# A change to a kernel

A Trainium2 kernel in raw Bass. Each change is traced through the code before it is run; then its result is given, and at the end why.

## The inputs

From the reference program:

~~~python
kernel_name = 'mk_decoder_preln_d1_seqx_r4_9d57a5'
~~~

The reference program's inputs, by name, type and shape:

~~~text
x: float32 [8, 256, 1024]
ctx_4096: float32 [8, 256, 1024]
L0_attn_Win: float32 [128, 1024]
L0_attn_bin: float32 [128]
L0_attn_ln1_w: float32 [4, 128]
L0_attn_ln1_b: float32 [4, 128]
L0_attn_phz_re: float32 [4, 128]
L0_attn_phz_im: float32 [4, 128]
L0_attn_lc_re: float32 [4, 128]
L0_attn_lc_im: float32 [4, 128]
L0_attn_sc_lin: float32 [4, 128]
L0_attn_ln2_w: float32 [4, 128]
L0_attn_ln2_b: float32 [4, 128]
L0_attn_W1: float32 [4, 512, 128]
L0_attn_b1: float32 [4, 512]
L0_attn_W2: float32 [4, 128, 512]
L0_attn_b2: float32 [4, 128]
L0_attn_lnl_w: float32 [128]
L0_attn_lnl_b: float32 [128]
L0_attn_Wout: float32 [1024, 128]
L0_attn_bout: float32 [1024]
L0_xattn_conv_w: float32 [1, 2, 7]
L0_xattn_bn_gamma: float32 [1]
L0_xattn_bn_beta: float32 [1]
L0_ffn_gate_w: float32 [1024, 8]
L0_ffn_expert_w: float32 [8, 1024, 1024]
~~~

## The kernel

This version passes the check below. Parts that the changes do not touch are left out, as marked.

~~~python
from contextlib import ExitStack
import concourse.bass as bass
from concourse import mybir
F32 = mybir.dt.float32
I32 = mybir.dt.int32
U32 = mybir.dt.uint32
BF16 = mybir.dt.bfloat16
ALU = mybir.AluOpType
ACT = mybir.ActivationFunctionType
AX = mybir.AxisListType
ds = bass.ds
P = 128
# ... lines 13 to 19 left out
def decoder_kernel(nc, x, ctx_map, w_in, b_in, ln1_w, ln1_b, phz_re, phz_im, lc_re, lc_im, sc_lin, ln2_w, ln2_b,
                   w1, b1, w2, b2, lnl_w, lnl_b, w_out, b_out, conv_w, bn_gamma, bn_beta, gate_w, expert_w, out):
    B, S, D = x.shape
    DM = w_in.shape[0]
    NL = ln1_w.shape[0]
    FF = w1.shape[1]
    E = gate_w.shape[1]
    N = B * S
    NT = N // P
    KD = D // P
    FT = FF // P
    CW = BANK
    CH = N // CW
    TPC = CW // P
    BPC = CW // S
    CT = S // P
# ... lines 36 to 51 left out
    with ctx:
# ... lines 53 to 56 left out
        X = sb("X", [P, NT, D])
        Xf = X[:, :, :].rearrange("p t d -> p (t d)")
# ... lines 59 to 61 left out
        H = sb("H", [P, N])
        nat = sb("nat", [P, TPC, D])
        natf = nat[:, :, :].rearrange("p u d -> p (u d)")
        fin = sb("fin", [P, 2, CW])
        bank = [ctx.enter_context(nc.psum_tensor(f"bank{i}", [P, BANK], F32)) for i in range(8)]
        ident = sb("ident", [P, P])
# ... lines 68 to 73 left out
        late = sb("late", [P, 2 * D])
        wout_t, bout_b = late[:, 0:D], late[:, D:2 * D]
# ... lines 76 to 82 left out
        st6 = sb("st6", [P, TPC, 12])
        mv = sb("mv", [P, TPC, 2])
        ve = sb("ve", [P, TPC, 4])
        rs = sb("rs", [P, TPC, 4])
# ... lines 87 to 93 left out
        win_t = in_t(D).rearrange("p (k m) -> p k m", k=KD)
        w1raw = in_t(FF).rearrange("p (t m) -> p t m", t=FT)
# ... lines 96 to 101 left out
        assert o <= KD * N
        LN1W, LN1B, SCL, LN2W, LN2B, B2, B1, RHO, UR0, UI0 = 0, 1, 2, 3, 4, 5, 6, 10, 11, 12
# ... lines 104 to 128 left out
        def hold(eng, done, n):
            eng.wait_ge(done, n)
            eng.sem_inc(held, 1)
        RQ = KD
# ... lines 133 to 142 stand in the diff
        b_rows = late[:, D + BANK:D + BANK + P // 2].bitcast(BF16)
        ln_stat = sem("ln_stat")
        ln_mean = sem("ln_mean")
# ... lines 146 to 148 left out
        norm_at = [late[:, 2 * D - (2 - m) * 5 * NT:2 * D - (1 - m) * 5 * NT] for m in range(2)]
        JUNK = D + BANK + P // 2
        assert JUNK + S <= 2 * D - 10 * NT
# ... lines 152 to 163 left out
        def ln_stats(dve, m, t):
            v = nc.vector
            u, n = t % TPC, m * NT + t + 1
            v.bn_stats(st6[:, u, 0:6], X[:, t, 0:BANK])
            v.bn_stats(st6[:, u, 6:12], X[:, t, BANK:D]).then_inc(ln_stat, 1)
# ... lines 169 to 175 left out
        def products(pe, t):
            for n in range(2):
                to = bank[2 + 2 * (t % 2) + n][:, :]
                cols = slice(n * BANK, (n + 1) * BANK)
                if t >= 2:
                    pe.wait_ge(x1_done, 2 * (t - 2) + n + 1)
                nc.tensor.matmul(to, yn[:, t * P:(t + 1) * P], wout_t[:, cols], start=True, stop=False)
                nc.tensor.matmul(to, b_rows, b_part[:, cols], start=False, stop=False)
                pe.wait_ge(x_in[t % RQ], IN_EMBED + (t // RQ) * 16 + 16)
                nc.tensor.matmul(to, ident[:, :], X[:, t, cols], start=False, stop=True).then_inc(o2_mm, 1)
        def rows(act, t):
            for n in range(2):
                hold(act, o2_mm, 2 * t + n + 1)
                nc.scalar.copy(X[:, t, n * BANK:(n + 1) * BANK], bank[2 + 2 * (t % 2) + n][:, :]).then_inc(x1_done, 1)
        VISITS = NL * CH
        FINAL = VISITS + CH
# ... lines 192 to 200 left out
        assert SLOTS_END >= FINAL - 2
        def masking(s):
            b, h = divmod(s - FIRST - 8, 2)
            return [] if not 0 <= b < B else [(b, 0), (b, 1)] if b == B - 1 else [(b, h)]
        so = 0
        def in_sel(*shape):
# ... lines 207 to 211 left out
            assert so <= 8192
            names = "abcd"[:len(shape)]
            return Tf[:, so - n:so].rearrange(f"p ({' '.join(names)}) -> p {' '.join(names)}", **dict(zip(names, shape)))
        cT = [Xf[:, 8192 + b * KD * S:8192 + (b + 1) * KD * S].rearrange("p (k s) -> p k s", k=KD) for b in range(KEPT - 1)] + [in_sel(KD, S)]
        tabf = tab.rearrange("p k l s -> p (k l s)")
        finf = fin[:, :, :].rearrange("p a n -> p (a n)")
        ROOMS = [[Xf[:, 2 * D:3 * D], Xf[:, 3 * D:4 * D]], [tabf[:, 0:D], tabf[:, D:2 * D]], [win_t.rearrange("p k m -> p (k m)"), finf]]
# ... lines 219 to 222 left out
        x_t = [Xf[:, e * D:(e + 1) * D].rearrange("p (k n) -> p k n", k=KD) for e in range(2)]
# ... lines 224 to 234 left out
        w2c = [in_sel(FT, P) for _ in range(2)]
# ... lines 236 to 246 left out
        ctx_in = [[sem(f"ctx_in{u}{h}") for h in range(CT)] for u in range(2)]
# ... lines 248 to 252 left out
        hid = Xf[:, 0:2 * FT * CW].rearrange("p (q t n) -> p q t n", q=2, t=FT)
        a_buf = Xf[:, 4096:6144]
        b_buf = Xf[:, 6144:8192]
        yn, sq = natf[:, 0:N], natf[:, N:2 * N]
        BC1, BC2, ZB, OB, HD, SMALL, TURN = 0, 1, 2, 3, (4, 5), 6, 7
# ... lines 258 to 260 left out
        sq1, var1, ve1, rt1, bc1, yn1 = (sem(n) for n in ("sq1", "var1", "ve1", "rt1", "bc1", "yn1"))
        sq2, var2, ve2, rt2, bc2, yn2 = (sem(n) for n in ("sq2", "var2", "ve2", "rt2", "bc2", "yn2"))
        act1, a_turn, b_turn, scanned, a_back, b_back, z_mm, h_mid = (sem(n) for n in ("act1", "a_turn", "b_turn", "scanned", "a_back", "b_back", "z_mm", "h_mid"))
        hid_mm, hid_act, o_mm, h_out = (sem(n) for n in ("hid_mm", "hid_act", "o_mm", "h_out"))
        def chunk(buf, v):
            return buf[:, (v % CH) * CW:(v % CH + 1) * CW]
        def by_seq(buf, v):
            return chunk(buf, v).rearrange("p (b s) -> p b s", b=BPC)
        def par(v, k):
            return layer_par[:, v // CH, k:k + 1]
        def var_at(v, first):
            at = (0 if first else 2 * TPC) + (v % 2) * TPC
            return bank[SMALL][:, at:at + TPC]
# ... lines 274 to 284 left out
        def prepared(s):
            p, step = divmod(s + 3, CH)
            return [(0, 0), (0, 1), (0, 2)] if s == -2 else [(p, step)] if 0 < p < NL and step < 3 else []
        with nc.Block() as block:
            @block.sync
            def _(sp):
# ... lines 291 to 297 left out
                def context(b):
# ... lines 299 to 305 left out
                    for h in range(CT):
# ... lines 307 to 323 left out
                sp.dma_start(bout_b, b_out.rearrange("(a d) -> a d", a=1).to_broadcast([P, D])).then_inc(ld_bout, 16)
# ... lines 325 to 340 left out
                context(5)
                weights(3)
                context(6)
# ... lines 344 to 349 stand in the diff
            def _(pool):
                g = nc.gpsimd
                n_chain = [1]
# ... lines 353 to 372 left out
                def power_x(q):
                    pool.wait_ge(e_ve, q + 1)
                    g.tensor_tensor(rs[:, q, :], ve[:, q, :], neg_half[:, 0:TPC], ALU.pow).then_inc(e_rt, 1)
# ... lines 376 to 382 left out
                def power(v, ve_done, done):
                    pool.wait_ge(ve_done, v + 1)
                    g.tensor_tensor(rs[:, v % CH, :], ve[:, v % CH, :], neg_half[:, 0:TPC], ALU.pow).then_inc(done, 1)
                def turn_in(v):
                    hold(pool, act1, v + 1)
                    g.tensor_tensor(by_seq(b_buf, v), by_seq(yn, v), sin_t[:, v // CH:v // CH + 1, :].to_broadcast([P, BPC, S]), ALU.mult).then_inc(b_turn, 1)
                def turn_out(v):
                    hold(pool, scanned, v + 1)
                    g.tensor_tensor(by_seq(b_buf, v), by_seq(b_buf, v), sin_t[:, v // CH:v // CH + 1, :].to_broadcast([P, BPC, S]), ALU.mult).then_inc(b_back, 1)
# ... lines 392 to 436 left out
                g.memset(ident[:, :], 0.0).then_inc(const_ready, 1)
# ... lines 438 to 466 left out
                for s in range(FIRST, SLOTS_END):
                    if 0 <= s + 4 < CH:
# ... lines 469 to 476 left out
                    if 0 <= s + 1 < VISITS:
                        turn_out(s + 1)
                    if 0 <= s < VISITS:
# ... lines 480 to 485 left out
                    if 0 <= s + 2 < VISITS:
# ... lines 487 to 492 left out
            def _(pe):
# ... lines 494 to 497 left out
                def variance(v, first, done):
                    for i in range(TPC):
                        mm = nc.tensor.matmul(var_at(v, first)[:, i:i + 1], chunk(sq, v)[:, i * P:(i + 1) * P], inv_col[:, :], start=True, stop=True)
                    mm.then_inc(done, 1)
                def spread(v, to, done):
                    for i in range(TPC):
                        mm = nc.tensor.matmul(bank[to][:, i * P:(i + 1) * P], rs[:, v % CH, i:i + 1].to_broadcast([P, P]), ident[:, :], start=True, stop=True)
                    mm.then_inc(done, 1)
                def var_first(v):
                    pe.wait_ge(sq1, v + 1)
                    if v >= 1:
                        pe.wait_ge(ve1, v)
                    if 3 <= v < VISITS + 3:
                        pe.wait_ge(ve2, v - 2)
                    if v >= 1:
                        pe.wait_ge(b1_set, min(max(v - 2, 0) // CH, NL - 1) + 1)
# ... lines 514 to 530 left out
                def z(v):
                    pe.wait_ge(cs_set, v // CH + 1)
                    pe.wait_ge(a_back, v + 1)
                    pe.wait_ge(b_back, v + 1)
                    if v >= 1:
                        pe.wait_ge(h_mid, v)
                    nc.tensor.matmul(bank[ZB][:, :], cs[v // CH % 2], chunk(a_buf, v), start=True, stop=False)
                    nc.tensor.matmul(bank[ZB][:, :], cs[v // CH % 2], chunk(b_buf, v), start=False, stop=True).then_inc(z_mm, 1)
                def hidden(v):
                    pe.wait_ge(w1_s, v // CH + 1)
                    pe.wait_ge(yn2, v + 1)
                    for t in range(FT):
                        if v * FT + t >= 2:
                            pe.wait_ge(hid_act, v * FT + t - 1)
                        nc.tensor.matmul(bank[HD[t % 2]][:, :], w1s[v // CH % 2][:, t * P:(t + 1) * P], chunk(yn, v), start=True, stop=True).then_inc(hid_mm, 1)
                def back(v, first, last):
                    if first == 0:
                        pe.wait_ge(w2_set, v // CH + 1)
                        if v >= 1:
                            pe.wait_ge(h_out, v)
                        pe.wait_ge(h_mid, v + 1)
                        nc.tensor.matmul(bank[OB][:, :], ident[:, :], chunk(H, v), start=True, stop=False)
                    for t in range(first, last):
                        pe.wait_ge(hid_act, v * FT + t + 1)
                        mm = nc.tensor.matmul(bank[OB][:, :], w2c[v // CH % 2][:, t, :], hid[:, v % 2, t, :], start=False, stop=(t == FT - 1))
                    if last == FT:
                        mm.then_inc(o_mm, 1)
                def fill(b, n):
                    if n == 0:
                        for h in range(CT):
                            pe.wait_ge(ctx_in[b % 2][h], (b // 2) * 16 + 16)
                    turn_free()
                    for k in (2 * n, 2 * n + 1):
                        for h in range(CT):
                            mm = nc.tensor.transpose(bank[TURN][:, (k % 2) * S + h * P:(k % 2) * S + (h + 1) * P],
                                                     cin(b, h)[:, k * P:(k + 1) * P], ident[:, :])
                    mm.then_inc(ctx_tp, 1)
                    in_turn[0] = [(ctx_set, 4 * b + n + 1)]
                def prepare(p, step):
                    if step == 0:
                        pe.wait_ge(w1_in, p * 16 + 16)
                        turn_free()
                        for t in range(FT):
                            mm = nc.tensor.transpose(bank[TURN][:, t * P:(t + 1) * P], w1raw[:, t, :], ident[:, :])
                        mm.then_inc(w1_tp, 1)
                        in_turn[0] = [(w1_u, p + 1), (w1_s, p + 1)]
                    if step == 1:
                        pe.wait_ge(w2_in, p * 16 + 16)
                        turn_free()
                        for t in range(FT):
                            mm = nc.tensor.matmul(bank[TURN][:, t * P:(t + 1) * P], w2raw[:, t * P:(t + 1) * P], center[:, :], start=True, stop=True)
                        mm.then_inc(w2_tp, 1)
                        in_turn[0] = [(w2_set, p + 1)]
                    if step == 2:
                        pe.wait_ge(w1_u, p + 1)
                        pe.wait_ge(ve1 if p == 0 else ve2, max(CH * p, 1))
                        for t in range(FT):
                            mm = nc.tensor.matmul(bank[SMALL][:, 32 + t:33 + t], w1u[:, t * P:(t + 1) * P], layer_par[:, p, LN2B:LN2B + 1], start=True, stop=True)
                        mm.then_inc(b1_mm, 1)
                dense = ones[:, :].bitcast(BF16).unsqueeze(1).to_broadcast([P, 2, 2 * P])
                def keep_busy(s, n):
                    if 0 <= s - 1 < VISITS:
                        pe.wait_ge(hid_act, s * FT)
                        for i in range(n):
                            nc.tensor.matmul(bank[HD[0]][:, :].rearrange("p (a n) -> p a n", a=2), ident[:, :].bitcast(BF16)[:, 0:P], dense, start=(i == 0), stop=(i == n - 1))
                def x_turned(t):
                    pe.wait_ge(x_in[t % RING], (t // RING) * 16 + 16)
                    for h in range(2):
                        if t >= 1:
                            pe.wait_ge(emb_tpev, 2 * t + h - 1)
                        for j in range(4):
                            k = 4 * h + j
                            mm = nc.tensor.transpose(bank[HD[h]][:, j * P:(j + 1) * P], x_row(t)[:, k * P:(k + 1) * P], ident[:, :])
                        mm.then_inc(emb_tp, 1)
                def embedded(t):
                    q, u = divmod(t, TPC)
# ... lines 607 to 609 left out
                    for k in range(KD):
                        mm = nc.tensor.matmul(bank[OB][:, u * P:(u + 1) * P], win_t[:, k, :], x_t[t % 2][:, k, :], start=(k == 0), stop=(k == KD - 1))
                    mm.then_inc(emb_mm, 1)
                def embed(q):
                    for u in range(TPC):
                        t = q * TPC + u
# ... lines 616 to 624 left out
                nc.tensor.transpose(bank[0][:, 0:59], rows_raw[0:59, :], ident[0:59, 0:59]).then_inc(set_pe, 1)
                pe.wait_ge(set_dve, 4)
                nc.tensor.matmul(bank[1][:, 0:NL], center[:, :], layer_par[:, :, B2], start=True, stop=True)
# ... lines 628 to 634 left out
                for s in range(FIRST, SLOTS_END):
                    b0, h0 = batch_at(s, 0)
                    if 0 <= s + 4 < CH:
                        embed(s + 4)
                    if s == -4:
                        pe.wait_ge(ld_wout, 16)
                        pe.wait_ge(set_dve, 30)
                        for t in range(KD):
                            mm = nc.tensor.transpose(bank[t // 4][:, (t % 4) * P:(t % 4 + 1) * P], wo_raw[:, t * P:(t + 1) * P], ident[:, :])
# ... lines 644 to 649 left out
                    if 0 <= s - 1 < VISITS:
                        hidden(s - 1)
                    if 0 <= s < VISITS:
                        z(s)
                    if 0 <= s + 2 < FINAL:
                        spread_first(s + 2)
                    if 0 <= s - 1 < VISITS:
                        back(s - 1, 0, 2)
                    if 0 <= s < VISITS:
                        var_second(s)
                    if 0 <= s - 1 < VISITS:
                        back(s - 1, 2, FT)
                    if b0 is not None:
                        fill(b0, 2 * h0)
                    keep_busy(s, 2)
                    for p, step in prepared(s):
                        if p > 0 and step == 2:
                            prepare(p, step)
                    if 0 <= s < VISITS:
                        spread_second(s)
                    keep_busy(s, 3)
                    if b0 is not None:
                        fill(b0, 2 * h0 + 1)
                    for p, step in prepared(s):
                        if p == 0 or step < 2:
                            prepare(p, step)
                    keep_busy(s, 2)
                    if 0 <= s + 3 < FINAL:
# ... lines 678 to 684 stand in the diff
                nc.tensor.matmul(bank[TURN][:, 0:1], ones[:, :], off_any[:, 0:1], start=True, stop=True).then_inc(off_mm, 1)
            @block.scalar
            def _(act):
                a = nc.scalar
                def square(v, done):
                    a.activation(chunk(sq, v), chunk(H, v), ACT.Square).then_inc(done, 1)
                def last(v):
                    act.wait_ge(o_mm, v + 1)
                    a.activation(chunk(sq, v), bank[OB][:, :], ACT.Square, bias=par(v, B2)).then_inc(sq1, 1)
                    a.activation(chunk(H, v), bank[OB][:, :], ACT.Identity, bias=par(v, B2)).then_inc(h_out, 1)
                def silu(v):
                    act.wait_ge(yn1, v + 1)
                    a.activation(chunk(yn, v), chunk(yn, v), ACT.Silu, scale=par(v, LN1W), bias=par(v, LN1B)).then_inc(act1, 1)
                def hidden(v):
                    act.wait_ge(b1_set, v // CH + 1)
                    for t in range(FT):
                        if v >= 2:
                            act.wait_ge(o_mm, v - 1)
                        act.wait_ge(hid_mm, v * FT + t + 1)
                        a.activation(hid[:, v % 2, t, :], bank[HD[t % 2]][:, :], ACT.Silu, bias=b1f[v // CH % 2][:, t:t + 1]).then_inc(hid_act, 1)
# ... lines 705 to 710 left out
                def count(b, at, sums, done, first, last):
                    for i in range(first, last):
                        out_ = unread[:, i, :] if b == 0 and done is not s2_sum else signs(b, i)
                        a.activation(out_, tile_y(b, i), ACT.Sign, bias=at[b % 2][:, i:i + 1], accum_out=sums[b % 2][:, i:i + 1]).then_inc(done, 1)
                def count_low(b, first, last):
                    hold(act, t0_set, b + 1)
                    count(b, t_lo, s_lo, s0_sum, first, last)
                def count_high(b, first, last):
                    hold(act, s0_sum, b * (2 * KD) + KD + first)
                    count(b, t_hi, s_hi, s0_sum, first, last)
                def count_third(b, first, last):
                    hold(act, t1_set, b + 1)
                    hold(act, s0_sum, b * (2 * KD) + 2 * KD)
                    count(b, t_1, s_1, s1_sum, first, last)
                def count_last(b, first, last):
# ... lines 726 to 729 left out
                    count(b, t_2, s_2, s2_sum, first, last)
                def prepare(p, step):
                    if step == 0:
                        act.wait_ge(w1_s, p + 1)
                        if p > 0:
                            hold(act, b1_mm, p)
                        a.copy(w1u, bank[TURN][:, :]).then_inc(w1_u, 1)
                    if step == 1:
                        if p >= 2:
                            hold(act, o_mm, (p - 1) * CH)
                        act.wait_ge(w2_tp, p + 1)
                        a.copy(w2c[p % 2].rearrange("p t m -> p (t m)"), bank[TURN][:, :]).then_inc(w2_set, 1)
                def x_copies(q):
                    for t in range(q * TPC, (q + 1) * TPC):
# ... lines 744 to 749 left out
                    a.copy(chunk(sq, q), bank[ZB][:, :]).then_inc(e_bcs, 1)
# ... lines 751 to 755 left out
                for s in range(FIRST, SLOTS_END):
                    b0, h0 = batch_at(s, 0)
                    if 0 <= s + 4 < CH:
# ... lines 759 to 763 left out
                    if s < 0:
# ... lines 765 to 768 left out
                        square(s + 4, sq1)
                        copies(b0, 2 * h0 + 1)
                        for p, step in prepared(s):
                            prepare(p, step)
# ... lines 773 to 777 left out
                    if s == 0:
                        act.wait_ge(h_mid, s + 1)
                        square(s, sq2)
# ... lines 781 to 786 left out
                    if 0 <= s - 1 < VISITS:
                        hidden(s - 1)
                    if starts(s, 3) is not None:
                        count_high(starts(s, 3), 0, KD)
                    if starts(s, 4) is not None:
                        count_third(starts(s, 4), 0, KD)
                    for p, step in prepared(s - 1):
                        if p > 0:
                            prepare(p, step)
                    if 0 <= s < VISITS:
                        act.wait_ge(h_mid, s + 1)
                        square(s, sq2)
                    if starts(s, 5) is not None:
                        count_last(starts(s, 5), 0, HT)
                    if starts(s, 2) is not None:
                        count_low(starts(s, 2), 0, HT)
                    if 0 <= s + 2 < VISITS:
                        silu(s + 2)
                    if starts(s, 5) is not None:
                        count_last(starts(s, 5), HT, KD)
                    if starts(s, 2) is not None:
                        count_low(starts(s, 2), HT, KD)
                    if b0 is not None:
                        copies(b0, 2 * h0)
                    if 0 <= s - 1 < VISITS:
# ... lines 812 to 818 stand in the diff
                v_ = nc.vector
                def turn_in(v):
                    hold(dve, act1, v + 1)
                    v_.tensor_tensor(by_seq(a_buf, v), by_seq(yn, v), cos_t[:, v // CH:v // CH + 1, :].to_broadcast([P, BPC, S]), ALU.mult).then_inc(a_turn, 1)
                def scan(v):
# ... lines 824 to 827 left out
                    rho = par(v, RHO).to_broadcast([P, S])
                    for b in range(BPC):
                        for buf, first in ((a_buf, UR0), (b_buf, UI0)):
                            part = by_seq(buf, v)[:, b, :]
                            sc = v_.tensor_tensor_scan(part, rho, part, par(v, first), ALU.mult, ALU.add)
                    sc.then_inc(scanned, 1)
                def turn_out(v):
                    hold(dve, scanned, v + 1)
                    v_.tensor_tensor(by_seq(a_buf, v), by_seq(a_buf, v), cos_t[:, v // CH:v // CH + 1, :].to_broadcast([P, BPC, S]), ALU.mult).then_inc(a_back, 1)
                def middle(v):
                    dve.wait_ge(z_mm, v + 1)
                    v_.tensor_tensor(chunk(H, v), chunk(H, v), bank[ZB][:, :], ALU.add).then_inc(h_mid, 1)
                def plus_eps(v, first, var_done, done):
                    dve.wait_ge(var_done, v + 1)
                    v_.tensor_scalar(ve[:, v % CH, :], var_at(v, first), EPS, None, ALU.add).then_inc(done, 1)
                def scale(v, src, bc_done, done):
                    if v >= CH:
                        hold(dve, h_out, v - CH + 1)
                    dve.wait_ge(bc_done, v + 1)
                    v_.tensor_tensor(chunk(yn, v), chunk(H, v), bank[src][:, :], ALU.mult).then_inc(done, 1)
                def stats(b, h):
                    if b > 0 and h == 0:
                        hold(dve, c_mean, b * KD)
                    hold(dve, ctx_set, 4 * b + 2 * h + 2)
# ... lines 852 to 892 left out
                def mask(b, h):
                    hold(dve, picked, 4 * b + 4)
                    hold(dve, w_set, 2 * b + 2)
                    for i in range(h * HT, (h + 1) * HT):
                        v_.tensor_scalar(signs(b, i), tile_y(b, i), thr[b % 2][:, i:i + 1], 0.0, ALU.is_le, ALU.add,
                                         accum_out=m_cnt[:, b * KD + i:b * KD + i + 1]).then_inc(masked_out, 1)
                def split_bias():
                    wf = w.rearrange("p a k s -> p (a k s)")
                    hi, mid, left = wf[:, 0:BANK].bitcast(BF16), wf[:, BANK:D].bitcast(BF16), wf[:, D:2 * D]
# ... lines 902 to 917 left out
                def prepare(p, step):
                    if step == 0:
                        if p >= 2:
                            dve.wait_ge(hid_mm, (p - 1) * CH * FT)
                        dve.wait_ge(w1_tp, p + 1)
                        v_.tensor_scalar(w1s[p % 2], bank[TURN][:, :], layer_par[:, p, LN2W:LN2W + 1], None, ALU.mult).then_inc(w1_s, 1)
                        if p >= 2:
                            dve.wait_ge(z_mm, (p - 1) * CH)
                        v_.tensor_scalar(cs[p % 2], center[:, :], layer_par[:, p, SCL:SCL + 1], None, ALU.mult).then_inc(cs_set, 1)
                    if step == 2:
                        if p >= 2:
                            dve.wait_ge(hid_act, (p - 1) * CH * FT)
                        dve.wait_ge(b1_mm, p + 1)
                        v_.tensor_tensor(b1f[p % 2], bank[SMALL][:, 32:32 + FT], layer_par[:, p, B1:B1 + FT], ALU.add).then_inc(b1_set, 1)
# ... lines 932 to 936 left out
                def x_stats(q):
                    for u in range(TPC):
# ... lines 939 to 941 left out
                        v_.bn_stats(st6[:, u, 6:12], x_row(t)[:, BANK:D]).then_inc(e_stat, 1)
                        hold(dve, e_stat, t + 1)
                        v_.bn_aggr(mv[:, u, :], st6[:, u, :]).then_inc(e_mean, 1)
                    hold(dve, e_mean, q * TPC + TPC)
                    v_.tensor_scalar(ve[:, q, :], mv[:, :, 1], EPS, None, ALU.add).then_inc(e_ve, 1)
                def embedded(q):
                    dve.wait_ge(emb_mm, q * TPC + TPC)
                    dve.wait_ge(e_bcs, q + 1)
                    v_.tensor_tensor(chunk(H, q), bank[OB][:, :], chunk(sq, q), ALU.mult).then_inc(e_h, 1)
                    hold(dve, e_h, q + 1)
                    v_.tensor_scalar(chunk(H, q), chunk(H, q), block_par[:, 0:1], None, ALU.add).then_inc(emb_ev, 1)
# ... lines 953 to 965 left out
                link(v_.tensor_scalar(center[:, :], ident[:, :], -1.0 / P, None, ALU.add))
                dve.wait_ge(set_pe, 1)
                link(v_.tensor_copy(layer_par[:, :, 0:6], bank[0][:, 0:24].rearrange("p (k l) -> p l k", k=6)))
                link(v_.tensor_copy(layer_par[:, :, B1:B1 + FT], bank[0][:, 40:56].rearrange("p (l t) -> p l t", l=NL)))
# ... lines 970 to 973 left out
                v_.bn_stats(st6[:, 0, 6:12], nat[:, 0, BANK:D]).then_inc(win_cent, 1)
# ... lines 975 to 994 left out
                assert n_link[0] == 18
# ... lines 996 to 1007 left out
                link(v_.tensor_copy(layer_par[:, :, B2], bank[1][:, 0:NL]))
                link(v_.tensor_copy(block_par[:, 0:1], bank[1][:, NL:NL + 1]))
                assert n_link[0] == 30
# ... lines 1011 to 1019 left out
                for s in range(FIRST, SLOTS_END):
                    b1, h1 = batch_at(s, 1)
                    b6, h6 = batch_at(s, 6)
                    if 0 <= s + 2 < FINAL:
                        plus_eps(s + 2, True, var1, ve1)
                    if 0 <= s + 5 < CH:
                        x_stats(s + 5)
                    if 0 <= s + 1 < VISITS:
                        turn_in(s + 1)
                    for p, step in prepared(s - 1):
                        if p > 0 and step == 0:
                            prepare(p, step)
                    if b6 is not None:
                        without_under(b6, h6)
                    if b1 is not None:
                        stats(b1, h1)
                        if h1 == 1:
                            means(b1)
                    if 0 <= s + 1 < VISITS:
                        scan(s + 1)
                    if 0 <= s < VISITS:
                        middle(s)
                    if b6 is not None:
                        greatest(b6, h6, 0)
                    if 0 <= s + 2 < FINAL:
                        scale(s + 2, BC1, bc1, yn1)
                    if 0 <= s + 1 < VISITS:
                        turn_out(s + 1)
                    for b, h in masking(s):
                        mask(b, h)
                    if 0 <= s < VISITS:
                        plus_eps(s, False, var2, ve2)
                    if b6 is not None:
                        taken(b6, h6)
                    if b6 is not None:
                        greatest(b6, h6, 1)
                        if h6 == 1:
                            pick(b6)
                    if 0 <= s + 4 < CH:
                        embedded(s + 4)
                    if s == -4:
                        dve.wait_ge(wo_ev, 2)
                        for n in range(2):
                            v_.tensor_scalar(wout_t[:, n * BANK:(n + 1) * BANK], bank[n][:, :], block_par[:, 1:2], None, ALU.mult).then_inc(wo_set, 1)
                    if s == -3:
                        dve.wait_ge(bo_mm, 1)
                        dve.wait_ge(ld_bout, 16)
                        for n in range(2):
                            v_.tensor_tensor(bout_b[:, n * BANK:(n + 1) * BANK], bank[n][:, :], bout_b[:, n * BANK:(n + 1) * BANK], ALU.add).then_inc(wo_set, 1)
                    for p, step in prepared(s):
                        if p == 0 or step == 2:
                            prepare(p, step)
                    if 0 <= s < VISITS:
                        scale(s, BC2, bc2, yn2)
                    if s in (0, 1):
                        taps(s)
                    if s == 1:
                        split_bias()
                hold(dve, masked_out, B * KD)
# ... lines 1079 to 1081 left out
                hold(dve, off_set, 2)
                v_.tensor_reduce(off_one, off, AX.X, ALU.max).then_inc(off_set, 1)
                hold(dve, off_set, 3)
# ... lines 1085 to 1096 stand in the diff
            def _(sp):
                missed = sp.value_load(off_i[0:1, 0:1], min_val=0, max_val=P)
                with sp.If(missed > 0):
# ... lines 1100 to 1104 left out
            def _(pe):
                missed = pe.value_load(off_i[0:1, 0:1], min_val=0, max_val=P)
                with pe.If(missed > 0):
                    with pe.Fori(0, B) as b:
                        pe.wait_ge(all_in, b * 16 + 16)
                        pe.wait_ge(all_w, b * 5 + 1)
                        for k in range(KD):
                            for h in range(CT):
                                mm = nc.tensor.transpose(bank[k // 2][:, (k % 2) * S + h * P:(k % 2) * S + (h + 1) * P],
                                                         cin_all[:, h, k * P:(k + 1) * P], ident[:, :])
                        mm.then_inc(all_tp, 1)
            @block.vector
            def _(dve):
                v = nc.vector
                missed = dve.value_load(off_i[0:1, 0:1], min_val=0, max_val=P)
                with dve.If(missed > 0):
# ... lines 1121 to 1123 left out
                    with dve.Fori(0, B) as b:
# ... lines 1125 to 1127 left out
                        for j in range(4):
                            v.tensor_scalar(w_all[:, 2 * j:2 * j + 2, PADS:WA], bank[j][:, :].rearrange("p (k s) -> p k s", k=2)[:, :, ::-1],
                                            -1.0, None, ALU.mult).then_inc(all_w, 1)
                        hold(dve, all_w, b * 5 + 6)
                        with dve.Fori(0, ROUNDS) as r:
                            n = (b * ROUNDS + r) * KD
                            for i in range(KD):
                                hold(dve, all_rep, n + i + 1)
                                v.max(top_all[:, i, :], w_all[:, i, :]).then_inc(all_max, 1)
                            for i in range(KD):
                                hold(dve, all_max, n + i + 1)
                                v.match_replace(w_all[:, i, :], top_all[:, i, :], w_all[:, i, :], -FLT_MAX).then_inc(all_rep, 1)
                        hold(dve, all_rep, b * (ROUNDS * KD) + (ROUNDS + 1) * KD)
                        v.tensor_scalar(M[:, :, ds(b * S, S)], w_all[:, :, PADS:WA][:, :, ::-1], -FLT_MAX, None, ALU.is_gt).then_inc(all_mask, 1)
        KU = KD // 2
        TB = (0, 1, 6, 7)
        UNITS = CT * B
        LAG = 3
# ... lines 1146 to 1148 left out
        crux = [H[:, u * KU * S:(u + 1) * KU * S].rearrange("p (k s) -> p k s", k=KU) for u in range(2)]
# ... lines 1150 to 1158 left out
        def unit(buf, n):
            b, h = divmod(n, CT)
            return buf[:, h * KU:(h + 1) * KU, b * S:(b + 1) * S]
        def pool_at(i, n):
            b, h = divmod(n, CT)
            return pooled[:, 0, i, h * KU:(h + 1) * KU, b]
        def first_part(pe, c, first, last):
# ... lines 1166 to 1168 left out
            for k in range(first, last):
                mm = nc.tensor.matmul(bank[P1_SUMS[c]][0:E, :], gate[:, k, :], T[:, k, c * GROUP:(c + 1) * GROUP], start=(k == 0), stop=(k == KD - 1))
            if last == KD:
# ... lines 1172 to 1213 left out
        either = small(E, NT)
# ... lines 1215 to 1268 left out
        nring = [H[:, u * D:(u + 1) * D] for u in range(2)]
# ... lines 1270 to 1290 left out
        with nc.Block() as block:
            @block.sync
            def _(sp):
                for t in range(EARLY, NT):
                    load_row(sp, t)
                for b in range(B):
                    for h in range(CT):
                        t = b * CT + h
# ... lines 1299 to 1312 left out
            def _(pool):
# ... lines 1314 to 1319 left out
                for b in range(B):
# ... lines 1321 to 1323 left out
                    for h in range(CT):
                        ln_pow(pool, 1, b * CT + h)
            @block.tensor
            def _(pe):
                def turned(t):
                    b, u = divmod(t, CT)
                    pe.wait_ge(ln_out, t + 1)
                    for j in range(KU):
                        if b > 0 and u == 0:
                            pe.wait_ge(t_set, (b - 1) * KD + 2 * j + 2)
                        for k in (2 * j, 2 * j + 1):
# ... lines 1335 to 1340 stand in the diff
                    if t >= 1 and t + LAG < NT:
                        products(pe, t + LAG)
                    if t != 1 and t < NT:
                        turned(t)
                    if NT - LAG <= t < NT + LAG - 1:
                        c, part = divmod(t - (NT - LAG), 2)
# ... lines 1347 to 1365 left out
                def back(b):
                    for n in range(2):
                        wait_gated(pe, b, n)
                        for h in range(CT):
                            if b > 0:
                                pe.wait_ge(x2_done, 4 * (b - 1) + 2 * n + h + 1)
                            for j in range(KU):
                                mm = nc.tensor.transpose(bank[BACK[2 * h + n]][:, j * P:(j + 1) * P], T[:, n * KU + j, b * S + h * P:b * S + (h + 1) * P], ident[:, :])
                            mm.then_inc(back_mm, 1)
                def first_turned(c):
                    pe.wait_ge(p1_cp, c + 1)
                    for u in range(GROUP // P):
                        t = c * (GROUP // P) + u
                        mm = nc.tensor.transpose(bank[P1_BANK][:, t * E:(t + 1) * E], by_expert[c % 2][:, u * P:(u + 1) * P], ident[0:E, 0:E])
                    mm.then_inc(p1_tp, 1)
                def second_part(t):
                    if t == 0:
                        pe.wait_ge(p1_cp, 2)
                    for n in range(2):
                        wait_gated(pe, t // CT, n)
# ... lines 1386 to 1394 left out
                for b in range(1, B):
# ... lines 1396 to 1399 left out
                    upto = CT * b if b < B - 2 else CT * b + 1 if b < B - 1 else CT * B
# ... lines 1401 to 1422 left out
            def _(act):
                a = nc.scalar
                def copies(b, first, last):
                    for k in range(first, last):
                        act.wait_ge(x1_tp, (CT * b + 1) * KU + k // 2 + 1)
                        a.activation(T[:, k, b * S:(b + 1) * S], bank[TB[k // 2]][:, (k % 2) * S:(k % 2 + 1) * S], ACT.Copy,
                                     accum_out=totals[:, k, b:b + 1]).then_inc(t_set, 1)
                def sums(n):
                    b, h = divmod(n, CT)
                    hold(act, cr_mul, n + 1)
                    if n > 0:
                        hold(act, cr_sum, n)
# ... lines 1435 to 1440 stand in the diff
                        copies(b, 0, KU)
                    if 0 <= t - LAG - 1 < UNITS:
                        sums(t - LAG - 1)
                    if t >= 2 and t % CT == 0 and b < B:
                        copies(b, KU, KD)
                    if t >= 1 and t + LAG < NT:
                        rows(act, t + LAG)
# ... lines 1448 to 1450 left out
                def gates_of(b):
# ... lines 1452 to 1457 left out
                    for k in range(KD):
                        ins = a.activation(gsel[b % 2][:, k, :], M[:, k, b * S:(b + 1) * S], ACT.Identity,
                                           scale=z[:, 0, k * B + b:k * B + b + 1], bias=z[:, 1, k * B + b:k * B + b + 1])
                        if k % KU == KU - 1:
                            ins.then_inc(gmul, 1)
                def normed(t):
                    h = t % CT
                    if t >= CT:
                        hold(act, nrm_st[h], (t // CT) * 16)
                    hold(act, ln_nb, t + 1)
                    a.activation(by_quarter[h], X[:, t, :].rearrange("p (k i a) -> p k i a", i=QK, k=KD), ACT.Identity,
                                 scale=rstd_of(1, t), bias=back_of(1, t)).then_inc(ln_out, 1)
                gates_of(0)
                gates_of(1)
                for b in range(B):
                    if b + 2 < B:
                        gates_of(b + 2)
                    if b > 0:
                        for h in range(CT):
                            normed((b - 1) * CT + h)
                for k in range(QK):
                    a.copy(sel[:, k, :].rearrange("p (i b) -> p i b", i=QK), ident[:, k * QP:(k + 1) * QP].unsqueeze(1).to_broadcast([P, QK, QP])).then_inc(r_sel, 1)
                a.copy(lane_row, iota_lane[:, :]).then_inc(r_sel, 1)
                a.activation(tile_base, step_t[:, 0, :].unsqueeze(2).to_broadcast([P, NT, WIDE]), ACT.Copy, scale=float(QK)).then_inc(r_sel, 1)
                for h in range(CT):
                    normed((B - 1) * CT + h)
# ... lines 1484 to 1486 left out
            def _(dve):
                v = nc.vector
                def crucial(n):
                    hold(dve, t_set, (n // CT) * KD + (n % CT + 1) * KU)
# ... lines 1491 to 1510 left out
                for t in range(NT + LAG + 1):
# ... lines 1512 to 1514 left out
                    if 0 <= t - LAG < UNITS:
                        crucial(t - LAG)
                    if t < NT:
                        normed(t)
                    if 0 <= t - LAG - 1 < UNITS:
                        maxima(t - LAG - 1)
# ... lines 1521 to 1629 left out
                assert n_route[0] == 14
# ... lines 1631 to 1670 left out
        xg = [Xf[:, u * D:(u + 1) * D] for u in range(IN_FLIGHT)]
        xgt = [Xf[:, (3 + u) * D:(4 + u) * D].rearrange("p (k n) -> p k n", k=KD) for u in range(IN_FLIGHT)]
# ... lines 1673 to 1675 left out
        yv = [Xf[:, (6 + u) * D:(7 + u) * D] for u in range(IN_FLIGHT)]
# ... lines 1677 to 1683 left out
        with nc.Block() as block:
            @block.sync
            def _(sp):
# ... lines 1687 to 1689 left out
                sp.wait_ge(cols_set, IN_FLIGHT)
                with sp.Fori(0, E // 2 - 1) as i:
                    for w in range(2):
                        used = sp.value_load(end_i[0:1, ds(i * 2 + w, 1)], min_val=1, max_val=SLOTS + 1)
                        sp.wait_ge(tile_mm, used)
                        sp.dma_start(wslot[:, w, :, :], expert_w[ds(i * 2 + w + 2, 1), :, :].rearrange("a (k p) n -> p (a k) n", p=P)).then_inc(w_in_sem[w], 16)
                        sp.wait_ge(w_in_sem[w], i * 16 + 32)
                        sp.sem_inc(w_ready, 1)
            @block.gpsimd
            def _(pool):
                g = nc.gpsimd
                def gather(j, u):
# ... lines 1702 to 1735 left out
            def _(pe):
                def products(i, u):
                    j = i * IN_FLIGHT + u
                    ready = pe.value_load(ready_i[0:1, ds(j, 1)], min_val=1, max_val=E)
                    odd = pe.value_load(odd_i[0:1, ds(j, 1)], min_val=0, max_val=1)
                    pe.wait_ge(w_ready, ready)
                    pe.wait_ge(xg_tp, j + 1)
                    pe.wait_ge(y_act, j + 1)
                    pe.wait_ge(y_dve, j + 1)
                    for n in range(2):
                        for k in range(KD):
                            mm = nc.tensor.matmul(bank[2 * u + n][:, :], xgt[u][:, k, :],
                                                  Tf[:, ds(odd * D + (k * N + n * BANK), BANK)], start=(k == 0), stop=(k == KD - 1))
                        mm.then_inc(y_mm if n == 0 else tile_mm, 1)
# ... lines 1750 to 1756 left out
                with pe.Fori(0, ITER) as i:
                    for u in range(IN_FLIGHT):
                        products(i, u)
                used = pe.value_load(end_i[0:1, E - 1:E], min_val=1, max_val=SLOTS + 1)
                for u, j in enumerate(LAST):
                    with pe.If(used > j + 1):
                        products(ITER, u)
# ... lines 1764 to 1778 left out
            def _(dve):
# ... lines 1780 to 1792 left out
                def second_half(j, u):
                    dve.wait_ge(cols_set, j + 1)
                    dve.wait_ge(tile_mm, j + 2)
                    v.tensor_scalar(yv[u][:, BANK:D], bank[2 * u + 1][:, :], col_p[u][:, 0:1], None, ALU.mult).then_inc(y_dve, 1)
# ... lines 1797 to 1874 left out
~~~

## The check

Each version is built for the chip and then run in the instruction-level simulator with its race detector on. The run must end, and the outputs must be finite and agree with the reference within bounds. A version can fail by a data race, a semaphore race, a deadlock, NaN or inf, wrong values, a read of memory that it has not written, or a refusal by the build. The simulator fills memory that was never written with NaN and refuses most reads of bytes that still belong to an earlier tile.

## Change 1, to the kernel above

~~~diff
--- before.py
+++ after.py
@@ -133,10 +133,11 @@
         x_in = [sem(f"x_in{u}") for u in range(RQ)]
         IN_EMBED = NT // RQ * 16
         b_split = sem("b_split")
-        EARLY = 4
+        EARLY = 8
+        FIRST_TILES = 2
         o2_mm, x1_done = sem("o2_mm"), sem("x1_done")
         def load_row(sp, t):
-            if t >= RQ + EARLY:
+            if t >= RQ + TPC:
                 sp.wait_ge(x1_done, 2 * (t - RQ) + 2)
             sp.dma_start(X[:, t, :], x2d[t * P:(t + 1) * P, :]).then_inc(x_in[t % RQ], 16)
         b_part = late[:, D:D + BANK].bitcast(BF16)
@@ -344,6 +345,7 @@
                 context(7)
                 sp.wait_ge(ld_gate, 16)
                 sp.wait_ge(o_mm, VISITS)
+                sp.wait_ge(z_mm, VISITS)
                 for t in range(EARLY):
                     load_row(sp, t)
             @block.gpsimd
@@ -678,7 +680,7 @@
                         var_first(s + 3)
                 pe.wait_ge(yn1, FINAL)
                 pe.wait_ge(b_split, 12)
-                for t in range(EARLY):
+                for t in range(FIRST_TILES):
                     products(pe, t)
                 pe.wait_ge(off_set, 4)
                 turn_free()
@@ -812,7 +814,7 @@
                         last(s - 1)
                     if b0 is not None:
                         copies(b0, 2 * h0 + 1)
-                for t in range(EARLY):
+                for t in range(FIRST_TILES):
                     rows(act, t)
             @block.vector
             def _(dve):
@@ -1085,12 +1087,12 @@
                 v_.tensor_scalar(off_any, off_one, 0.25, None, ALU.is_gt).then_inc(off_set, 1)
                 hold(dve, off_mm, 1)
                 v_.tensor_copy(off_i[:, :], bank[TURN][:, 0:1]).then_inc(off_set, 1)
-        free = TPC * D
+        free = EARLY * D
         cin_all = Xf[:, free:free + CT * D].rearrange("p (h l) -> p h l", h=CT)
         WA = S + PADS
         w_all = Xf[:, free + CT * D:free + CT * D + KD * WA].rearrange("p (i s) -> p i s", i=KD)
-        assert free + CT * D + KD * WA <= 3 * free
-        top_all = Xf[:, 3 * free:3 * free + KD * 8].rearrange("p (i s) -> p i s", i=KD)
+        assert free + CT * D + KD * WA <= NT * D - KD * 8
+        top_all = Xf[:, NT * D - KD * 8:NT * D].rearrange("p (i s) -> p i s", i=KD)
         all_in, all_tp, all_w, all_max, all_rep, all_mask = (sem(n) for n in ("all_in", "all_tp", "all_w", "all_max", "all_rep", "all_mask"))
         with nc.Block() as block:
             @block.sync
@@ -1335,6 +1337,8 @@
                             at = (k % 2) * S + u * P
                             mm = nc.tensor.transpose(bank[TB[j]][:, at:at + P], ring[u][:, k * P:(k + 1) * P], ident[:, :])
                         mm.then_inc(x1_tp, 1)
+                for t in range(FIRST_TILES, LAG + 1):
+                    products(pe, t)
                 for t in range(NT + LAG + 1):
                     if t == 1:
                         turned(t)
@@ -1435,6 +1439,8 @@
                     for k in range(KU):
                         ins = a.activation(junk[k], crux[n % 2][:, k, :], ACT.Copy, accum_out=pooled[:, 1, 0, h * KU + k, b:b + 1])
                     ins.then_inc(cr_sum, 1)
+                for t in range(FIRST_TILES, LAG + 1):
+                    rows(act, t)
                 for t in range(NT + LAG + 2):
                     b = (t - 2) // CT
                     if t >= 2 and t % CT == 0 and b < B:
~~~

### Trace

1. The hunks, in order.
 - a) `EARLY` goes from 4 to 8, `FIRST_TILES = 2` is new, and the `load_row` guard becomes `t >= RQ + TPC`. This touches X, `x_in[0..7]` and `x1_done`.
 - b) sync gains `wait_ge(z_mm, VISITS)` and now loads rows 0..7 in the first block.
 - c) PE runs `products` for tiles 0, 1 only in the first block (banks 2..5, `o2_mm`).
 - d) ACT runs `rows` for tiles 0, 1 only there (`x1_done`).
 - e) The fallback buffers `cin_all`, `w_all`, `top_all` move inside Xf.
 - f) PE in the later block gains `products` for tiles 2 and 3 before its loop.
 - g) ACT in the later block gains `rows` for tiles 2 and 3 before its loop.

2. Sizes. The first-block views give D = 1024 (two banks of 512), KD = 8 and RQ = 8. `cT` and the fallback transposes fit S = 256, so CT = 2. `yn, sq = natf[:, 0:N], natf[:, N:2 * N]` with natf of 4·1024 columns gives N = 2048. Hence NT = 16, CH = 4, TPC = 4, B = 8 and FT = 4. `IN_EMBED` = 16//8·16 = 32. LAG = 3, so `range(FIRST_TILES, LAG + 1)` is {2, 3}.

3. Memory under the early rows. Rows 0..3 cover Xf 0:4096, which is `hid`. Its last reader is `back`, closed by `o_mm, VISITS`. Rows 4..7 cover 4096:8192, which is `a_buf` and `b_buf`. Could a turn or a scan still be using them? `z(v)` waits for `a_back` and `b_back` at v+1, and those follow `scanned`. The `z_mm` increment sits on the matmul that reads `b_buf`, issued after the one that reads `a_buf`, and matmuls complete in program order. The added `sp.wait_ge(z_mm, VISITS)` therefore covers both buffers. The printed `x_t` and `ROOMS` views lie at or below column 4096, and `cT` starts at 8192. Lines 224 to 234, 236 to 246 and 248 to 252 are left out, and nothing is assumed from them.

4. Fallback space. `free` = 8192, `cin_all` is 8192:10240, and `w_all` starts at 10240. `top_all` is 16320:16384. The new assert needs 8·WA <= 6080, so WA <= 760; the old one allowed 768. PADS is not printed, but with S = 256 it would have to exceed 504 to fail. The regions are disjoint from rows 0..7, so loads still in flight do not meet the fallback writes.

5. Tile sequence on PE and ACT. The first block does 0 and 1. The later block does 2 and 3, then its loop does `products(pe, t + LAG)` from t = 1, which is tile 4 onward. Every tile comes once and in order, so the `o2_mm` thresholds 2t+n+1 still match. Products for tile 2 go to banks 2 and 3 after `x1_done` >= 1 and >= 2, both from `rows(0)`. Tile 3 goes to banks 4 and 5 after `x1_done` >= 3 and >= 4. The fallback also writes banks 0..3 in its own block, but tiles 2 and 3 are no longer held there, and tile 0 was evacuated by ACT. `yn`, `wout_t`, `b_rows` and `b_part` were already read in the later block for tile 4 onward.

6. Deadlock question. `load_row(12)` waits `x1_done` >= 2·4+2 = 10, the end of `rows(4)`. That needs `products(4)`, which needs only row 4, already loaded. `load_row(15)` waits 16, which is tile 7. No cycle appears in the printed waits. DVE's wait on `x1_done` before its statistics is at lines 1512 to 1514 or 169 to 175, left out.

7. Semaphore `x_in`, by hand. After embedding each of the eight stands at 32. Row t increments `x_in[t % 8]` by 16, and `products(t)` waits for `IN_EMBED + (t // RQ) * 16 + 16`: 48 for t < 8, 64 for t >= 8. Rows t and t+8 share one semaphore. X has a separate slot for all 16 tiles, so between these rows the guard in `load_row` serves to keep the two increments apart.
 - t = 12..15: `x1_done` >= 2(t−8)+2 means `rows(t−8)` is done, hence `products(t−8)` passed its wait at 48. Row t−8 has fully landed before row t is issued.
 - t = 8, 9: no wait, but tiles 0 and 1 are consumed by PE in the first block, where `products` saw 48.
 - t = 10, 11: no wait, because 10 < 12. Tiles 2 and 3 are now consumed in the later block, by the instructions of hunk f.

8. Is there another line that sees row 2 landed before row 10 is issued? In the old code `products(pe, 2)` and `products(pe, 3)` ran in the first block, so the block boundary carried that fact to sync. Those waits left with hunk c. In the printed code sync waits for no `x_in` after its `load_row` calls. The fallback block's printed lines wait on `all_in`, `all_w` and others. A block boundary can order the engines' instructions, but the arrival of these row loads, which sync issues, is known through their semaphores. The Trainium skill's DMA page says completion is not FIFO per issuing engine, and that two DMAs in flight on one semaphore can let a wait pass early because the later one's engine completions fill the count.

9. The failure spelled out. Sync enters the later block with `for t in range(EARLY, NT)` and issues rows 8, 9, 10, 11 at once. Row 10 adds to `x_in[2]`, while PE's `pe.wait_ge(x_in[2], 48)` for tile 2 stands in the same block, unordered with it. With row 2 at, say, +14 and row 10 at +2, the value is 48 and PE may read X[:, 2] before it is full. `x_in[3]` with rows 3 and 11 has the same fault. In simulated time row 2 probably landed long before, so values may come out right. The ordering is still missing, and a race detector looks at exactly that.

10. Ranking. Memory overlap, banks, tile order and deadlock close on printed lines. What remains is that the wait at 48 on `x_in[2]` and `x_in[3]` can be met by increments of two different DMAs. The missing edge is there on every schedule. The unordered data read is a consequence of the same wait, so the semaphore race is the expected report. The residual doubt is whether the block boundary counts as waiting for outstanding DMAs, which no printed line shows.

Verdict before the run: it fails with a semaphore race (chance of passing: 13 in 100).

### Result

The version failed with a semaphore race.

~~~text
SemaphoreRace: SP (I-5605) increments semaphore 114:x_in2 from 48 to 64 and is not ordered after PE (I-5803)'s wait for it >= 48, which can be met by SP (I-148) (incremented it to 48) and also by this update: on hardware the wait may pass after either.
~~~

## Trying a fix

Steps 7 to 9 found it: `x_in2` is their `x_in[2]`. I-148 is row 2's load, reaching 48; I-5605 is row 10's, reaching 64; I-5803 is the wait in `products(pe, 2)`. The guard must start at `RQ + FIRST_TILES`, which also covers row 11.

~~~diff
--- before.py
+++ after.py
@@ -138,5 +138,5 @@
         o2_mm, x1_done = sem("o2_mm"), sem("x1_done")
         def load_row(sp, t):
-            if t >= RQ + TPC:
+            if t >= RQ + FIRST_TILES:
                 sp.wait_ge(x1_done, 2 * (t - RQ) + 2)
             sp.dma_start(X[:, t, :], x2d[t * P:(t + 1) * P, :]).then_inc(x_in[t % RQ], 16)
~~~

Row 10 then waits for `x1_done` >= 6 and row 11 for 8. Those counts follow `rows` and `products` of tiles 2 and 3, hence PE's waits at 48. Both tiles need rows loaded in the first block and `x1_done` counts that `rows(0)` and `rows(1)` supply there, so no cycle arises. Rows 8 and 9 still rest on the block boundary, as before. The residual risk is a left-out reader, likely DVE's statistics, that assumed tiles 2 and 3 were finished in the first block. Chance of passing: 86 in 100.

The patched version passed the check.

The run confirms that the check passes with rows 10 and 11 behind `x1_done` >= 6 and >= 8; the patched version was not run on a chip. This cures the fault and keeps the rest of change 1. It gives up issuing those two rows at once on entering the later block. The one guard mends both, though row 11 was not tested alone. The forecast's "likely DVE's statistics" guessed at left-out lines.

## Why change 1 failed

The deciding rule: an increment that a `>=` wait did not count, but that can also meet it, must be ordered after that wait, or after the increments that it counted. The race message reports that row 10's increment is not ordered after PE's wait, and that either increment can meet that wait. Before the change, the first block held the waits for tiles 2 and 3, before SP reached rows 10 and 11.

The Trainium skill's DMA page carries the rule to the chip, where part of `X[:, 2]` could be read stale if row 2 were still in flight. How often was not run.

The trace in hindsight. The forecast was right, and steps 7 to 9 decided it.

Step 6 is false in "which needs only row 4": `products(4)` also waits for `x1_done` >= 5 and >= 6, counts that `rows(2)` supplies. The printed waits still form no cycle, and the run of the patched version ended.

The report settles step 10's doubt. PE's wait and row 10's update both stand after the block boundary, so the boundary cannot order one before the other. Had it waited for row 2's load, row 10's increment would have been ordered after the increment that the wait counted, which is safe; the race was reported, so it gave no such order. The `x_in[3]` case is not in the message; the patched version does not have it. Steps 3, 4 and 6 left matters open on omitted lines: other Xf views, `PADS`, and DVE's wait. Step 10 is therefore false where it says that memory overlap and deadlock "close on printed lines". The passing run reported no fault there.

To carry over. When a consumer's semaphore wait moves to a later block, check each later DMA that increments the same ring semaphore. Its increment must be ordered after that wait, or after the increments that the wait counts. Here the guard in `load_row` gives that order, so its first index must follow the new split.
